# A change to a kernel

A Trainium2 kernel in raw Bass. Each change is traced through the code before it is run; then its result is given, and at the end why.

## The inputs

The reference program's inputs, by name, type and shape:

~~~text
L0_attn_hidden_states: float32 [4, 512, 1024]
L0_attn_W_in: float32 [4096, 1024]
L0_attn_conv_w: float32 [2048, 4]
L0_attn_conv_b: float32 [2048]
L0_attn_Wx: float32 [96, 2048]
L0_attn_dt_ln_w: float32 [64]
L0_attn_b_ln_w: float32 [16]
L0_attn_c_ln_w: float32 [16]
L0_attn_Wdt: float32 [2048, 64]
L0_attn_dt_bias: float32 [2048]
L0_attn_A: float32 [2048, 16]
L0_attn_D_param: float32 [2048]
L0_attn_W_out: float32 [1024, 2048]
L0_ffn_W: float32 [1024, 1024]
L0_ffn_b: float32 [1024]
L0_ffn_A: float32 [64, 1024]
L0_ffn_B: float32 [1024, 64]
L0_ffn_gate_w: float32 [4, 1024]
L0_ffn_gate_b: float32 [4]
~~~

## The kernel

This version passes the check below. Parts that the changes do not touch are left out, as marked.

~~~python
from contextlib import ExitStack
import concourse.bass as bass
from concourse import mybir
F32 = mybir.dt.float32
F32R = mybir.dt.float32r
ALU = mybir.AluOpType
ACT = mybir.ActivationFunctionType
AX = mybir.AxisListType
P = 128
MIXER_EPS = 1e-6
LN_EPS = 1e-5
LORA_RANKS = (8, 16, 32, 64)
SOFTPLUS_CAP = 30.0
NSEQ, T, H, D, N, R = 4, 512, 1024, 2048, 16, 64
TT, HT, DT = T // P, H // P, D // P
GT = 4
NG = DT // GT
S = R + 2 * N
KC = 4
NR = len(LORA_RANKS)
WK = 4
IN_HEAD = range(DT)
def low_of(b, k):
    return ("x_low" if b else "x_first", (b, k))
UNITS = [(b, g, n) for b in range(NSEQ) for g in range(NG) for n in range(N)]
PER_SEQ = NG * N
BANKS, SCRATCH, RAW, SPLIT = 3, 4, 4, 4
DECAYS, TURNED, DRIVES = 3, 2, 3
ADDED = TT - 1
GATES_BEFORE = (4, 16, 8, 4)
TURN_FIRST, ADD_FIRST = 30, 4
ENGINES = ("PE", "DVE", "ACT", "POOL", "SP")
class Once:
    def __init__(self, engine):
        self.engine, self.reached = engine, {}
    def wait_ge(self, semaphore, value):
        if self.reached.get(id(semaphore), 0) < value:
            self.engine.wait_ge(semaphore, value)
            self.reached[id(semaphore)] = value
class Plan:
    DELAY = {"PE": 0.25, "DVE": 0.13, "ACT": 0.13, "POOL": 0.15, "SP": 2.0}
    def __init__(self):
        self.pieces, self.work = {}, {e: [] for e in ENGINES}
        self.count, self.total = {}, {}
        self.pools = {"bank": BANKS, "scratch": SCRATCH, "raw": RAW, "split": SPLIT}
        self.place, self.before, self.prior = {}, {}, {}
        self.weights = []
    def put(self, engine, due, us, stage, key, needs=(), take=(), give=(), spare=0, kb=0):
        assert (stage, key) not in self.pieces, (stage, key)
        self.pieces[stage, key] = dict(engine=engine, due=due, us=us, name=(stage, key), needs=list(needs), take=list(take),
                                       give=list(give), spare=spare, kb=kb, order=len(self.pieces))
    def arrange(self):
        def e_of(name):
            return self.pieces[name]["engine"]
# ... lines 55 to 116 left out
def make_plan():
    plan = Plan()
    put = plan.put
    uses = {}
    def raw_weight(what, due, last, kb=256):
        n = uses[what] = uses.get(what, 0) + 1
        w = (what, n)
        plan.weights.append(dict(kind="raw", what=what, free=last, key=w))
        put("SP", due, 0.35, "raw_load", ("raw", w), take=[("raw", w)], kb=kb)
        return w
# ... lines 127 to 139 left out
    def split_product(stage, key, tile, due, needs, scratch):
        source, s = (lambda k: ("x1_low", (key[0], k))) if stage == "f_mm" else (lambda k: low_of(key[0], k)), key[0]
        for k in range(HT):
            if k % WK == 0:
                w, there = split_weight((tile, k // WK), due + k * 0.3, (stage, (*key, k + WK - 1)))
            put("PE", due + k * 0.3, 0.69, stage, (*key, k), [there, source(k), *(needs if k == 0 else [(stage, (*key, k - 1))])],
                take=[("bank", (stage, key))] if k == 0 else scratch if k == HT - 1 else [],
                give=[("split", w)] if k % WK == WK - 1 else [], spare=1 if k == 0 else 0)
    def products(b):
        return [(stage, (b, j, HT - 1)) for stage in ("u_mm", "g_mm") for j in range(DT)]
    def u_job(b, j, due):
        key = (b, j)
        split_product("u_mm", key, j, due, [], [("scratch", ("u", key))])
        put("ACT", due + 3, 0.69, "u_tap", key, [("u_mm", (b, j, HT - 1)), ("taps", 0)])
        put("DVE", due + 3.5, 2.18, "u_conv", key, [("u_tap", key)])
        put("ACT", due + 4, 0.53, "u_tanh", key, [("u_conv", key)])
        put("DVE", due + 4.5, 0.585, "u_silu", key, [("u_tanh", key)] + ([("o_mm", (b - 2, h, DT - 1)) for h in range(HT)] if b > 1 else []),
            give=[("bank", ("u_mm", key)), ("scratch", ("u", key))])
        return 8 * 0.69
    def g_job(b, j, due):
        key = (b, j)
        split_product("g_mm", key, DT + j, due, [], [("scratch", ("g", key))])
        put("ACT", due + 3, 0.5, "g_tanh", key, [("g_mm", (b, j, HT - 1))])
        put("DVE", due + 3.5, 0.57, "g_silu", key, [("g_tanh", key)], give=[("bank", ("g_mm", key))])
        put("SP", due + 4, 0.35, "g_store", key, [("g_silu", key)], give=[("scratch", ("g", key))], kb=256)
        return 8 * 0.69
    def ssm_job(b, due):
        whole = [("u_silu", (b, j)) for j in range(DT)]
        ws = [raw_weight(("w_x", i), due - 6, ("ssm_mm", (b, TT - 1)), 192) for i in range(DT // WK)]
        for tt in range(TT):
            put("PE", due + tt * 0.1, 3.6, "ssm_mm", (b, tt), whole + [("raw_load", ("raw", w)) for w in ws] if tt == 0 else
                [("ssm_mm", (b, tt - 1))], take=[("bank", ("ssm_mm", b))] if tt == 0 else [],
                give=[("raw", w) for w in ws] if tt == TT - 1 else [])
        put("ACT", due + 0.4, 0.5, "ssm_copy", b, [("ssm_mm", (b, TT - 1))] + ([("ssm_turn_b", b - 1)] if b else []) + (
            [("route_mask", b - 2)] if b > 1 else []), give=[("bank", ("ssm_mm", b))])
        put("DVE", due + 0.5, 3.0, "ssm_stat", b, [("ssm_copy", b)] + ([("ssm_turn_dt", b - 1)] if b else []) + (
            [("route_turn", b - 2)] if b > 1 else []))
        put("ACT", due + 0.6, 2.8, "ssm_sqrt", b, [("ssm_stat", b)])
        put("DVE", due + 0.7, 4.5, "ssm_norm", b, [("ssm_sqrt", b)])
        put("PE", due + 0.8, 0.45, "ssm_turn_dt", b, [("ssm_norm", b)], take=[("bank", ("ssm_turn_dt", b))])
        put("PE", due + 0.8, 0.45, "ssm_turn_b", b, [("ssm_norm", b)],
            take=[("bank", ("ssm_turn_b", b)), ("scratch", ("b_cols", b))])
        put("ACT", due + 0.9, 0.67, "dt_cols", b, [("ssm_turn_dt", b)] + ([("delta_mm", (b - 1, NG - 1, t)) for t in range(GT)] if b else []),
            give=[("bank", ("ssm_turn_dt", b))])
        put("ACT", due + 1.0, 0.67, "b_cols", b, [("ssm_turn_b", b)], give=[("bank", ("ssm_turn_b", b))])
        put("SP", due + 1, 0.35, "b_store", b, [("b_cols", b)], give=[("scratch", ("b_cols", b))], kb=32)
        return TT * 3.6 + 1.0
    def delta_job(b, g, half, due):
        tiles, old = (2 * half, 2 * half + 1), []
        if (b, g) >= (0, 2):
            b0, g0 = (b, g - 2) if g >= 2 else (b - 1, g + 2)
            old = [("decay", (UNITS.index((b0, g0, N - 1)), t)) for t in tiles] + [("du", (b0, g0))]
        beside = [("scan", (UNITS.index((b, g - 1, 4 * half + 1)), 0))] if g else []
        for t in tiles:
            key = (b, g, t)
            put("PE", due, 1.0, "delta_mm", key, [("dt_cols", b), *old, *beside, *[("delta_mm", (b, g, t - 1))] * (t % 2)],
                take=[("bank", ("delta_mm", (b, g, x))) for x in tiles] if t % 2 == 0 else [])
            put("DVE", due + 0.6, 0.645, "d_min", key, [("delta_mm", key), *old])
        put("ACT", due + 0.9, 2.3, "d_exp", (b, g, half), [("d_min", (b, g, t)) for t in tiles])
        put("ACT", due + 0.9, 2.6, "d_ln", (b, g, half), [("d_exp", (b, g, half))])
        for t in tiles:
            put("DVE", due + 1.2, 0.655, "d_max", (b, g, t), [("d_ln", (b, g, half))], give=[("bank", ("delta_mm", (b, g, t)))])
    def y_job(b, g, t, due):
        key, last = (b, g, t), UNITS.index((b, g, N - 1))
        put("SP", due - 3, 0.35, "g_load", key, [("g_store", (b, g * GT + t)), ("drive", last)],
            take=[("scratch", ("y", key))], spare=1, kb=256)
        put("PE", due, 0.45, "y_turn", key, [("add", (last, tt)) for tt in range(ADDED)] + [("sum", last)],
            take=[("bank", ("y_turn", key))])
        put("DVE", due + 0.3, 0.655, "y_skip", key, [("y_turn", key), ("du", (b, g))], give=[("bank", ("y_turn", key))])
        put("POOL", due + 2, 1.23, "y_gate", key, [("g_load", key), ("y_skip", key)], give=[("scratch", ("y", key))])
    def turn_back(name, s, h, due, needs):
        key = (s, h)
        product = ("bank", (name + "_mm", key))
        put("ACT", due, 0.56, name + "_copy", key, needs, give=[product])
        put("PE", due + 1, 0.45, name + "_turn", key, [(name + "_copy", key)], take=[("bank", (name + "_turn", key))],
            give=[("scratch", (name, key))])
        put("DVE", due + 1.5, 0.585, name + "_add", key, [(name + "_turn", key), ("rows_load", s)] + (
            [("x1_turn", (s, i)) for i in range(HT)] if name == "f" else []), give=[("bank", (name + "_turn", key))])
        return 0.45
    def out_job(s, h, due):
        key = (s, h)
        for k in range(DT):
            last = ("o_mm", (s, h, k | (WK - 1)))
            if k % WK == 0:
                w = raw_weight(("w_out", h, k // WK), due + 0.4 * k - 4, last)
            put("PE", due + 0.4 * k, 0.86, "o_mm", (s, h, k), [("raw_load", ("raw", w))] + (
                [("o_mm", (s, h, k - 1))] if k else [("y_gate", (s, j // GT, j % GT)) for j in range(DT)]),
                take=[("bank", ("o_mm", key))] if k == 0 else [("scratch", ("o", key))] if k == DT - 1 else [],
                give=[("raw", w)] if k % WK == WK - 1 else [], spare=1 if k == 0 else 0)
        return DT * 0.86 + turn_back("o", s, h, due + 6.5, [("o_mm", (s, h, DT - 1))])
    def ffn_job(s, h, due):
        split_product("f_mm", (s, h), 2 * DT + h, due, [("route_mm", (s, TT - 1))], [])
        put("PE", due + 3, 0.53, "f_lora", (s, h), [("lora_cols", s), ("f_mm", (s, h, HT - 1))], take=[("scratch", ("f", (s, h)))])
        return 8 * 0.69 + 0.53 + turn_back("f", s, h, due + 3.5, [("f_lora", (s, h))])
    def norm(name, s, due):
        added = [("o_add" if name == "ln1" else "f_add", (s, h)) for h in range(HT)]
        for i in range(TT):
            put("DVE", due + 0.1 * i, 1.4, name + "_stats", (s, i), added)
        put("DVE", due + 0.5, 0.3, name + "_var", s, [(name + "_stats", (s, i)) for i in range(TT)] + (
            [("ln1_norm", (s, TT - 1))] if name == "ln2" else [("ln2_norm", (s - 1, TT - 1))] if s else []))
        put("ACT", due + 0.6, 2.8, name + "_sqrt", s, [(name + "_var", s)])
        put("DVE", due + 0.7, 0.5, name + "_shift", s, [(name + "_sqrt", s)])
        for i in range(TT):
            put("ACT", due + 0.8 + 0.1 * i, 1.1, name + "_norm", (s, i), [(name + "_shift", s)])
    def x1_job(s, h, due):
        key = (s, h)
        old = products(s + 1) if s + 1 < NSEQ else [("f_mm", (s - 1, i, HT - 1)) for i in range(HT)]
        put("PE", due, 0.45, "x1_turn", key, [("ln1_norm", (s, TT - 1)), *old], take=[("bank", ("x1_turn", key))])
        put("ACT", due + 0.3, 0.59, "x1_high", key, [("x1_turn", key), *old])
        put("DVE", due + 0.6, 0.585, "x1_low", key, [("x1_high", key)], give=[("bank", ("x1_turn", key))])
        return 0.45
    def route_job(s, due):
        ws = [raw_weight(("route", i), due - 5, ("route_mm", (s, TT - 1)), 136) for i in range(HT // WK)]
        for tt in range(TT):
# ... lines 254 to 268 left out
    def beside(b):
        s, jobs = b - 1, []
        if 0 <= b < NSEQ:
            first = max(GATES_BEFORE[b], 8)
            jobs += [(5.5, lambda due, j=j: g_job(b, j, due)) for j in range(GATES_BEFORE[b], first)]
        if s >= 0:
            jobs += [(14.2, lambda due, h=h: out_job(s, h, due)) for h in range(HT)]
        if 0 <= b < NSEQ:
            jobs += [(5.5, lambda due, j=j: g_job(b, j, due)) for j in range(first, DT)]
        if s >= 0:
            jobs += [(4.0, lambda due: norm("ln1", s, due))]
            jobs += [(0.9, lambda due, h=h: x1_job(s, h, due)) for h in range(HT)]
            jobs += [(16.5, lambda due: route_job(s, due))]
            jobs += [(6.5, lambda due, h=h: ffn_job(s, h, due)) for h in range(HT)]
            jobs += [(0.0, lambda due: norm("ln2", s, due + 6))]
        if b + 1 < NSEQ:
            if b >= 0:
                jobs += [(4.0, lambda due: load_x(b + 1, due))]
            gates = GATES_BEFORE[b + 1] if b >= 0 else 0
            for j in range(DT):
                jobs += [(5.5, lambda due, j=j: u_job(b + 1, j, due))]
                jobs += [(5.5, lambda due, i=i: g_job(b + 1, i, due)) for i in range(j * gates // DT, (j + 1) * gates // DT)]
            jobs += [(20.0, lambda due: ssm_job(b + 1, due))]
            jobs += [(2.0, lambda due, half=half: delta_job(b + 1, 0, half, due)) for half in range(2)]
            jobs += [(5.5, lambda due, j=j: g_job(b + 1, j, due)) for j in range(gates, GATES_BEFORE[b + 1])]
        total, at = sum(cost for cost, _ in jobs), 0.0
        start, steps = (-150, 140) if b < 0 else (4 * PER_SEQ * b, 4 * PER_SEQ - 60)
        for cost, job in jobs:
            job(start + steps * at / total)
            at += cost
    def load_x(b, due):
        old = [("f_mm", (b - 2, h, HT - 1)) for h in range(HT)] if b > 1 else products(0) if b else []
        for k in range(HT):
            put("SP", due - 4 + 0.1 * k, 0.35, "raw_load", ("x", (b, k)), take=[("raw", (b, k))], kb=256)
            put("ACT", due + 0.1 * k, 0.62, "x_high", (b, k), [("raw_load", ("x", (b, k))), *old])
            put("POOL" if b else "DVE", due + 0.1 * k, 1.28 if b else 0.69, *low_of(b, k), [("x_high", (b, k))], give=[("raw", (b, k))])
    load_x(0, -200)
    put("SP", -185, 1.5, "consts", 0)
    put("DVE", -180, 0.5, "taps", 0, [("consts", 0)])
    put("SP", -20, 0.35, "rows_load", 0, kb=2048)
    for b in range(-1, NSEQ + 1):
        beside(b)
    for s in range(NSEQ):
        due = 4 * PER_SEQ * (s + 2) - 40
        put("SP", due, 0.35, "rows_store", s, [("ln2_norm", (s, TT - 1))], kb=2048)
        if s + 1 < NSEQ:
            put("SP", due + 1, 0.35, "rows_load", s + 1, [("rows_store", s)], kb=2048)
    for s, (b, g, n) in enumerate(UNITS):
        q = 4 * s
        put("SP", q - 10, 0.35, "fetch", s, [("b_store", b)] + ([("drive", s - 2)] if s > 1 else []), kb=256)
        if n == 0:
            put("POOL", q - 8.5, 4.95, "du", (b, g), [("d_max", (b, g, t)) for t in range(GT)] +
                [("u_silu", (b, g * GT + t)) for t in range(GT)] + ([("drive", s - 1)] if s else []))
# ... lines 322 to 332 left out
        for tt in range(TT):
# ... lines 334 to 344 left out
def build_mixer_ffn(nc, ins, out):
    x_rows, x_cols = ins["x_rows"], ins["x_cols"]
    plan = make_plan()
    place, before, count = plan.place, plan.before, plan.count
    with ExitStack() as ctx:
        def sbuf(name, shape, dtype=F32):
            return ctx.enter_context(nc.sbuf_tensor(name, shape, dtype))
        def psum(name, shape):
            return ctx.enter_context(nc.psum_tensor(name, shape, F32))
        def sem(name):
            return ctx.enter_context(nc.semaphore(name))
        b_rows_dram = nc.dram_tensor("b_rows", [NSEQ, N, T], F32, kind="Internal").ap()
        split_dram = nc.dram_tensor("w_split", [2 * DT + HT, HT // WK, P, 2, WK * P], F32, kind="Internal").ap()
        gates_dram = nc.dram_tensor("gates", [NSEQ, DT, P, T], F32, kind="Internal").ap()
        rows = sbuf("rows", [P, TT, H])
        cols_high = sbuf("cols_high", [P, HT, T], F32R)
        cols_low = sbuf("cols_low", [P, HT, T], F32R)
        raw = [sbuf(f"w_raw{i}", [P, WK * P]) for i in range(RAW)]
        split = [sbuf(f"w_split{i}", [P, 2, WK * P], F32R) for i in range(SPLIT)]
        chan = [sbuf(f"channels{i}", [P, DT, T]) for i in range(2)]
# ... lines 365 to 369 left out
        scratch = [sbuf(f"scratch{i}", [P, T]) for i in range(SCRATCH)]
# ... lines 371 to 398 left out
        banks = [psum(f"bank{i}", [P, T]) for i in range(BANKS)]
        state_banks = [psum(f"state_t{i}", [P, GT * P]) for i in range(TURNED)]
        decay = [psum(f"decay{i}", [P, T]) for i in range(DECAYS)]
        DMAS = ("raw_load", "w_load", "w_store", "g_store", "g_load", "rows_load", "rows_store", "b_store", "fetch", "consts")
        signal = {stage: sem(f"{stage}_done") for stage in plan.total if stage not in DMAS}
        raw_loaded = [sem(f"raw_loaded{i}") for i in range(RAW)]
        split_loaded = [sem(f"split_loaded{i}") for i in range(SPLIT)]
        split_stored = [sem(f"split_stored{i}") for i in range(SPLIT)]
        gate_stored = [sem(f"gate_stored{i}") for i in range(SCRATCH)]
        gate_loaded = [sem(f"gate_loaded{i}") for i in range(SCRATCH)]
        b_loaded = [sem(f"b_loaded{i}") for i in range(2)]
        rows_loaded, b_stored, out_stored, const_loaded = (
            sem("rows_loaded"), sem("b_stored"), sem("out_stored"), sem("const_loaded"))
        identity_zeroed, identity_made = sem("identity_zeroed"), sem("identity_made")
        vector_chain = sem("vector_chain")
        landed, stores, raised = {}, {}, {}
        for _, stage, key in plan.work["SP"]:
            if stage == "consts":
                continue
# ... lines 418 to 424 left out
                to, by = gate_stored[place["scratch", ("g", key)]], 16
            elif stage == "g_load":
                to, by = gate_loaded[place["scratch", ("y", key)]], 16
            elif stage == "fetch":
                to, by = b_loaded[key % 2], 16
            else:
                to, by = {"rows_load": rows_loaded, "b_store": b_stored, "rows_store": out_stored}[stage], 16
            raised[id(to)] = raised.get(id(to), 0) + by
            landed[stage, key] = (to, raised[id(to)])
        def read(s, tt):
            return done("add", (s, tt)) if tt < ADDED else done("scale", s)
        def done(stage, key):
            return landed[stage, key] if (stage, key) in landed else (signal[stage], count[stage, key])
# ... lines 438 to 443 left out
        CONSTS = 16 * len(consts)
# ... lines 445 to 451 left out
        def k_tiles(slot, cols=P):
            return slot[:, 0:WK * cols].rearrange("p (k m) -> p k m", k=WK)
        block = ctx.enter_context(nc.Block())
        @block.sync
        def _(engine):
            e = Once(engine)
            def load_consts():
                for dst, src in consts:
                    engine.dma_start(dst, src).then_inc(const_loaded, 16)
            for _, stage, key in plan.work["SP"]:
                if stage == "consts":
                    load_consts()
                elif stage == "raw_load":
# ... lines 465 to 478 left out
                        engine.dma_start(k_tiles(slot), ins["w_out"][h][:, i * WK:(i + 1) * WK, :]).then_inc(arrived, 16)
# ... lines 480 to 482 left out
                    else:
                        i = what[0][1]
                        both = k_tiles(slot, R + NR)
                        engine.dma_start(both[:, :, 0:R], ins["lora_a"][:, i * WK:(i + 1) * WK, :]).then_inc(arrived, 16)
                        engine.dma_start(both[:, :, R:R + NR], ins["gate_w"][:, i * WK:(i + 1) * WK, :]).then_inc(arrived, 16)
                elif stage == "w_store":
                    pair = split[place["split", key]]
                    e.wait_ge(*done("w_low", key))
                    engine.dma_start(split_dram[key[0]], pair[:, :, :].bitcast(F32)).then_inc(split_stored[place["split", key]], 16)
                elif stage == "w_load":
                    pair = split[place["split", key]]
# ... lines 494 to 500 left out
                elif stage == "g_store":
                    i = place["scratch", ("g", key)]
                    e.wait_ge(*done("g_silu", key))
                    engine.dma_start(gates_dram[key], scratch[i][:, :]).then_inc(gate_stored[i], 16)
                elif stage == "g_load":
                    b, g, t = key
# ... lines 507 to 511 left out
                elif stage == "b_store":
                    i = place["scratch", ("b_cols", key)]
                    e.wait_ge(*done("b_cols", key))
                    engine.dma_start(b_rows_dram[key, :, :], scratch[i][0:N, :]).then_inc(b_stored, 16)
                elif stage == "fetch":
                    b, g, n = UNITS[key]
                    e.wait_ge(*done("b_store", b))
                    if key > 1:
                        e.wait_ge(*done("drive", key - 2))
                    engine.dma_start(b_bcast[key % 2][:, :], b_rows_dram[b, n, :].partition_broadcast(P)).then_inc(b_loaded[key % 2], 16)
                elif stage == "rows_load":
                    if key:
                        e.wait_ge(*done("rows_store", key - 1))
                    engine.dma_start(rows[:, :, :], x_rows[key].rearrange("(a p) h -> p a h", p=P)).then_inc(rows_loaded, 16)
                elif stage == "rows_store":
                    e.wait_ge(*done("ln2_norm", (key, TT - 1)))
                    engine.dma_start(out[key].rearrange("(a p) h -> p a h", p=P), rows[:, :, :]).then_inc(out_stored, 16)
            for semaphore in [out_stored, b_stored, *gate_stored, *split_stored]:
                if id(semaphore) in raised:
                    e.wait_ge(semaphore, raised[id(semaphore)])
        @block.tensor
        def _(engine):
            e = Once(engine)
            def bank_of(stage, key):
                if before["bank", (stage, key)] is not None:
                    e.wait_ge(*done(*before["bank", (stage, key)]))
                return banks[place["bank", (stage, key)]]
            def turned(bank, tiles):
                for i, tile in enumerate(tiles):
                    last = engine.transpose(bank[0:tile.shape[1], i * P:(i + 1) * P], tile, identity[:, :])
                return last
            e.wait_ge(identity_made, 1)
            for _, stage, key in plan.work["PE"]:
# ... lines 545 to 551 left out
                    turned(state_banks[i % TURNED], [states[:, t, tt * P:(tt + 1) * P] for t in range(GT)]).then_inc(signal["turn"])
                elif stage in ("u_mm", "g_mm", "f_mm"):
                    b, j, k = key
                    bank = banks[place["bank", (stage, (b, j))]]
                    if k == 0:
                        bank_of(stage, (b, j))
                    if k == 0 and stage == "f_mm":
                        e.wait_ge(*done("route_mm", (b, TT - 1)))
                    w = slot_of[stage, (b, j, k | (WK - 1))]
                    e.wait_ge(*done("w_low" if w[1] <= kept_at[w[0]] else "w_load", w))
                    high, low = (k_tiles(split[place["split", w]][:, i, :]) for i in range(2))
                    e.wait_ge(*(done("x1_low", (b, k)) if stage == "f_mm" else done(*low_of(b, k))))
                    first, last = k == 0, k == HT - 1 and stage != "f_mm"
                    engine.matmul(bank[:, :], high[:, k % WK, :], cols_high[:, k, :], start=first, stop=False)
                    engine.matmul(bank[:, :], high[:, k % WK, :], cols_low[:, k, :], start=False, stop=False)
                    engine.matmul(bank[:, :], low[:, k % WK, :], cols_high[:, k, :], start=False, stop=last).then_inc(signal[stage])
                elif stage == "f_lora":
                    h = key[1]
                    half, col = h // (HT // 2), h % (HT // 2) * P
                    bank = banks[place["bank", ("f_mm", key)]]
                    e.wait_ge(*done("lora_cols", key[0]))
                    engine.matmul(bank[:, :], lora_b[half * R:(half + 1) * R, col:col + P],
                                  lora_cols[half * R:(half + 1) * R, :], start=False, stop=True).then_inc(signal["f_lora"])
                elif stage == "o_mm":
                    s, h, k = key
                    bank = banks[place["bank", ("o_mm", (s, h))]]
                    if k == 0:
                        bank_of("o_mm", (s, h))
                        for j in range(DT):
                            e.wait_ge(*done("y_gate", (s, j // GT, j % GT)))
                    w = raw_of["o_mm", (s, h, k | (WK - 1))][0]
                    e.wait_ge(*done("raw_load", ("raw", w)))
                    tile = k_tiles(raw[place["raw", w]])
                    engine.matmul(bank[:, :], tile[:, k % WK, :], chan[s % 2][:, k, :], start=(k == 0),
                                  stop=(k == DT - 1)).then_inc(signal["o_mm"])
                elif stage in ("o_turn", "f_turn"):
                    name = stage[0]
                    bank = bank_of(stage, key)
                    e.wait_ge(*done(name + "_copy", key))
                    cols = scratch[place["scratch", (name, key)]]
                    turned(bank, [cols[:, tt * P:(tt + 1) * P] for tt in range(TT)]).then_inc(signal[stage])
                elif stage == "y_turn":
                    b, g, t = key
                    bank = bank_of(stage, key)
                    for tt in range(ADDED):
                        e.wait_ge(*done("add", (UNITS.index((b, g, N - 1)), tt)))
                    e.wait_ge(*done("sum", UNITS.index((b, g, N - 1))))
                    turned(bank, [y_acc[:, tt, t * P:(t + 1) * P] for tt in range(TT)]).then_inc(signal["y_turn"])
                elif stage == "delta_mm":
# ... lines 601 to 605 left out
                    engine.matmul(bank[:, :], wdt[half * R:(half + 1) * R, col:col + P],
                                  dt_cols[half * R:(half + 1) * R, :], start=True, stop=True).then_inc(signal["delta_mm"])
                elif stage == "ssm_mm":
                    b, tt = key
# ... lines 610 to 615 left out
                    for k in range(DT):
                        w = raw_of["ssm_mm", (b, TT - 1)][k // WK]
                        e.wait_ge(*done("raw_load", ("raw", w)))
                        m = engine.matmul(dst[:, tt, :], chan[b % 2][:, k, tt * P:(tt + 1) * P],
                                          k_tiles(raw[place["raw", w]], S)[:, k % WK, :], start=(k == 0), stop=(k == DT - 1))
# ... lines 621 to 634 left out
                elif stage == "route_mm":
                    s, tt = key
                    C = R + NR
# ... lines 638 to 648 left out
                                              k_tiles(raw[place["raw", w]], C)[:, k % WK, :],
# ... lines 650 to 658 left out
        def _(engine):
            e = Once(engine)
            linked = 0
            for _, stage, key in plan.work["DVE"]:
# ... lines 663 to 703 left out
                elif stage == "u_silu":
# ... lines 705 to 707 left out
                    if b > 1:
                        for h in range(HT):
                            e.wait_ge(*done("o_mm", (b - 2, h, DT - 1)))
                    engine.scalar_tensor_tensor(chan[b % 2][:, j, :], bank[:, :], 1.0, conv[:, :], ALU.add, ALU.mult).then_inc(signal["u_silu"])
                elif stage == "g_silu":
                    bank, gate = banks[place["bank", ("g_mm", key)]], scratch[place["scratch", ("g", key)]]
                    e.wait_ge(*done("g_tanh", key))
                    engine.scalar_tensor_tensor(gate[:, :], gate[:, :], 1.0, bank[:, :], ALU.add, ALU.mult).then_inc(signal["g_silu"])
                elif stage == "d_min":
# ... lines 717 to 719 left out
                    if (b, g) >= (0, 2):
                        b0, g0 = (b, g - 2) if g >= 2 else (b - 1, g + 2)
                        e.wait_ge(*done("decay", (UNITS.index((b0, g0, N - 1)), t)))
                        e.wait_ge(*done("du", (b0, g0)))
                    engine.tensor_scalar(delta[:, g % 2, t, :], bank[:, :], dt_bias[:, j:j + 1], SOFTPLUS_CAP,
# ... lines 725 to 732 left out
                    j = g * GT + t
                    u, bank = chan[b % 2][:, j, :], banks[place["bank", ("y_turn", key)]]
                    e.wait_ge(*done("y_turn", key))
                    e.wait_ge(*done("du", (b, g)))
                    engine.scalar_tensor_tensor(u, u, d_param[:, j:j + 1], bank[:, :], ALU.mult, ALU.add).then_inc(signal["y_skip"])
                elif stage in ("o_add", "f_add"):
                    s, h = key
                    dst = rows[:, :, h * P:(h + 1) * P]
                    e.wait_ge(*done("rows_load", s))
                    e.wait_ge(*done(stage[0] + "_turn", key))
                    if stage == "f_add":
                        for h2 in range(HT):
                            e.wait_ge(*done("x1_turn", (s, h2)))
                    bank = banks[place["bank", (stage[0] + "_turn", key)]]
                    engine.tensor_tensor(dst, bank[:, :].rearrange("p (a q) -> p a q", a=TT), dst, ALU.add).then_inc(signal[stage])
                elif stage in ("ln1_stats", "ln2_stats"):
                    s, tt = key
                    for h in range(HT):
                        e.wait_ge(*done("o_add" if stage == "ln1_stats" else "f_add", (s, h)))
                    for i in range(H // 512):
                        engine.bn_stats(ln_stats[:, tt, i, :], rows[:, tt, i * 512:(i + 1) * 512]).then_inc(vector_chain)
                        linked += 1
                    e.wait_ge(vector_chain, linked)
                    engine.bn_aggr(ln_mv[:, tt, :], ln_stats[:, tt, :, :]).then_inc(signal[stage])
                elif stage in ("ln1_var", "ln2_var"):
# ... lines 758 to 760 left out
                    elif key:
                        e.wait_ge(*done("ln2_norm", (key - 1, TT - 1)))
                    engine.tensor_scalar(ln_rstd[:, :], ln_mv[:, :, 1], LN_EPS, None, ALU.add).then_inc(signal[stage])
                elif stage in ("ln1_shift", "ln2_shift"):
# ... lines 765 to 773 left out
                    engine.tensor_tensor(cols_low[:, k, :], raw[place["raw", key]][:, :], cols_high[:, k, :].bitcast(F32),
                                         ALU.subtract).then_inc(signal["x_first"])
# ... lines 776 to 778 left out
                    engine.tensor_tensor(cols_low[:, h, :], banks[place["bank", ("x1_turn", key)]][:, :],
                                         cols_high[:, h, :].bitcast(F32), ALU.subtract).then_inc(signal["x1_low"])
# ... lines 781 to 868 left out
        def _(engine):
            e = Once(engine)
            def scratch_of(holder):
                prior = before["scratch", holder]
                if prior is not None:
                    e.wait_ge(*done(*prior))
                return scratch[place["scratch", holder]]
            def products_done(b):
                for j in range(DT):
                    e.wait_ge(*done("u_mm", (b, j, HT - 1)))
                    e.wait_ge(*done("g_mm", (b, j, HT - 1)))
            for _, stage, key in plan.work["ACT"]:
# ... lines 881 to 966 left out
                    b, g, half = key
                    e.wait_ge(*done("d_exp", key))
                    for t in (2 * half, 2 * half + 1):
                        m = engine.activation(delta[:, g % 2, t, :], delta[:, g % 2, t, :], ACT.Ln, bias=1.0)
                    m.then_inc(signal["d_ln"])
                elif stage in ("o_copy", "f_copy"):
                    s, h = key
                    cols = scratch_of((stage[0], key))
                    e.wait_ge(*(done("o_mm", (s, h, DT - 1)) if stage == "o_copy" else done("f_lora", key)))
                    bias = 0.0 if stage == "o_copy" else ffn_b[:, h:h + 1]
                    engine.activation(cols[:, :], banks[place["bank", (stage[0] + "_mm", key)]][:, :], ACT.Identity,
                                      bias=bias).then_inc(signal[stage])
                elif stage in ("ln1_norm", "ln2_norm"):
                    s, tt = key
                    e.wait_ge(*done(stage[:3] + "_shift", s))
# ... lines 982 to 986 left out
                elif stage == "x1_high":
                    s, h = key
                    e.wait_ge(*done("x1_turn", key))
                    if s + 1 < NSEQ:
                        products_done(s + 1)
                    else:
                        for h2 in range(HT):
                            e.wait_ge(*done("f_mm", (s - 1, h2, HT - 1)))
                    engine.activation(cols_high[:, h, :], banks[place["bank", ("x1_turn", key)]][:, :], ACT.Copy).then_inc(signal["x1_high"])
                elif stage == "route_copy":
                    C = R + NR
                    e.wait_ge(*done("route_mm", (key, TT - 1)))
                    e.wait_ge(*done("ssm_turn_b", min(key + 1, NSEQ - 1)))
                    if key == NSEQ - 1:
                        e.wait_ge(*done("route_mask", key - 1))
# ... lines 1002 to 1006 left out
                elif stage == "lora_cols":
                    e.wait_ge(*done("route_turn", key))
                    if key:
                        for h in range(HT):
                            e.wait_ge(*done("f_lora", (key - 1, h)))
                    engine.activation(lora_cols[:, :], banks[place["bank", ("route_turn", key)]][:, :], ACT.Copy).then_inc(signal["lora_cols"])
                else:
# ... lines 1014 to 1052 left out
                    engine.tensor_tensor(y, y, gate[:, :], ALU.mult).then_inc(signal["y_gate"])
# ... lines 1054 to 1056 left out
                    engine.tensor_tensor(pair[:, 1, :], raw[place["raw", key]][:, :], pair[:, 0, :].bitcast(F32),
                                         ALU.subtract).then_inc(signal["w_low"])
# ... lines 1059 to 1061 left out
                    engine.tensor_tensor(cols_low[:, k, :], raw[place["raw", key]][:, :], cols_high[:, k, :].bitcast(F32),
                                         ALU.subtract).then_inc(signal["x_low"])
                else:
                    raise AssertionError(stage)
def kernel(**inputs):
# ... lines 1067 to 1069 left out
    P = 128
# ... lines 1071 to 1073 left out
    D = g["L0_attn_W_out"].shape[1]
    R = g["L0_attn_dt_ln_w"].shape[0]
    def lhs_tiles(w):
        m, k = w.shape
        return w.reshape(m // P, P, k // P, P).transpose(0, 3, 2, 1)
    def by_partition(v):
        return np.moveaxis(v.reshape(-1, P, *v.shape[1:]), 0, 1)
    def on_halves(w):
        return np.concatenate(np.split(w, 2, axis=1), axis=0)
# ... lines 1083 to 1086 left out
        "w_out": lhs_tiles(g["L0_attn_W_out"]),
# ... lines 1088 to 1106 left out
    ins = {k[3:]: nc.dram_tensor(k, v.shape, mybir.dt.from_np(v.dtype), kind="ExternalInput").ap()
           for k, v in arrays.items()}
    out = nc.dram_tensor("out", x.shape, F32, kind="ExternalOutput").ap()
# ... lines 1110 to 1113 left out
~~~

## The check

Each version is built for the chip and then run in the instruction-level simulator with its race detector on. The run must end, and the outputs must be finite and agree with the reference within bounds. A version can fail by a data race, a semaphore race, a deadlock, NaN or inf, wrong values, a read of memory that it has not written, or a refusal by the build. The simulator fills memory that was never written with NaN and refuses most reads of bytes that still belong to an earlier tile.

## Change 1, to the kernel above

~~~diff
--- before.py
+++ after.py
@@ -27,8 +27,9 @@
 BANKS, SCRATCH, RAW, SPLIT = 3, 4, 4, 4
 DECAYS, TURNED, DRIVES = 3, 2, 3
 ADDED = TT - 1
-GATES_BEFORE = (4, 16, 8, 4)
+GATES_BEFORE = (4, 16, 12, 12)
 TURN_FIRST, ADD_FIRST = 30, 4
+OUT_PARTS = [(range(DT),)] * (NSEQ - 1) + [(range(2 * GT), range(2 * GT, 3 * GT), range(3 * GT, DT))]
 ENGINES = ("PE", "DVE", "ACT", "POOL", "SP")
 class Once:
     def __init__(self, engine):
@@ -207,32 +208,30 @@
             take=[("bank", ("y_turn", key))])
         put("DVE", due + 0.3, 0.655, "y_skip", key, [("y_turn", key), ("du", (b, g))], give=[("bank", ("y_turn", key))])
         put("POOL", due + 2, 1.23, "y_gate", key, [("g_load", key), ("y_skip", key)], give=[("scratch", ("y", key))])
-    def turn_back(name, s, h, due, needs):
-        key = (s, h)
-        product = ("bank", (name + "_mm", key))
-        put("ACT", due, 0.56, name + "_copy", key, needs, give=[product])
+    def turn_back(name, key, due, needs):
+        put("ACT", due, 0.56, name + "_copy", key, needs, give=[("bank", (name + "_mm", key))])
         put("PE", due + 1, 0.45, name + "_turn", key, [(name + "_copy", key)], take=[("bank", (name + "_turn", key))],
             give=[("scratch", (name, key))])
-        put("DVE", due + 1.5, 0.585, name + "_add", key, [(name + "_turn", key), ("rows_load", s)] + (
-            [("x1_turn", (s, i)) for i in range(HT)] if name == "f" else []), give=[("bank", (name + "_turn", key))])
-        return 0.45
-    def out_job(s, h, due):
-        key = (s, h)
-        for k in range(DT):
+        put("DVE", due + 1.5, 0.585, name + "_add", key, [(name + "_turn", key), ("rows_load", key[0])] + (
+            [("x1_turn", (key[0], i)) for i in range(HT)] if name == "f" else []), give=[("bank", (name + "_turn", key))])
+    def out_job(s, h, part, due):
+        key, tiles = (s, h, part), OUT_PARTS[s][part]
+        for k in tiles:
             last = ("o_mm", (s, h, k | (WK - 1)))
             if k % WK == 0:
-                w = raw_weight(("w_out", h, k // WK), due + 0.4 * k - 4, last)
-            put("PE", due + 0.4 * k, 0.86, "o_mm", (s, h, k), [("raw_load", ("raw", w))] + (
-                [("o_mm", (s, h, k - 1))] if k else [("y_gate", (s, j // GT, j % GT)) for j in range(DT)]),
-                take=[("bank", ("o_mm", key))] if k == 0 else [("scratch", ("o", key))] if k == DT - 1 else [],
-                give=[("raw", w)] if k % WK == WK - 1 else [], spare=1 if k == 0 else 0)
-        return DT * 0.86 + turn_back("o", s, h, due + 6.5, [("o_mm", (s, h, DT - 1))])
+                w = raw_weight(("w_out", h, k // WK), due + 0.4 * (k - tiles[0]) - 4, last)
+            put("PE", due + 0.4 * (k - tiles[0]), 0.86, "o_mm", (s, h, k), [("raw_load", ("raw", w))] + (
+                [("o_mm", (s, h, k - 1))] if k > tiles[0] else [("y_gate", (s, j // GT, j % GT)) for j in tiles]),
+                take=[("bank", ("o_mm", key))] if k == tiles[0] else [("scratch", ("o", key))] if k == tiles[-1] else [],
+                give=[("raw", w)] if k % WK == WK - 1 else [], spare=1 if k == tiles[0] else 0)
+        turn_back("o", key, due + 0.4 * len(tiles), [("o_mm", (s, h, tiles[-1]))])
     def ffn_job(s, h, due):
-        split_product("f_mm", (s, h), 2 * DT + h, due, [("route_mm", (s, TT - 1))], [])
+        split_product("f_mm", (s, h), 2 * DT + h, due, [], [])
         put("PE", due + 3, 0.53, "f_lora", (s, h), [("lora_cols", s), ("f_mm", (s, h, HT - 1))], take=[("scratch", ("f", (s, h)))])
-        return 8 * 0.69 + 0.53 + turn_back("f", s, h, due + 3.5, [("f_lora", (s, h))])
+        turn_back("f", (s, h), due + 3.5, [("f_lora", (s, h))])
     def norm(name, s, due):
-        added = [("o_add" if name == "ln1" else "f_add", (s, h)) for h in range(HT)]
+        added = [("o_add", (s, h, part)) for h in range(HT) for part in range(len(OUT_PARTS[s]))] if name == "ln1" else [
+            ("f_add", (s, h)) for h in range(HT)]
         for i in range(TT):
             put("DVE", due + 0.1 * i, 1.4, name + "_stats", (s, i), added)
         put("DVE", due + 0.5, 0.3, name + "_var", s, [(name + "_stats", (s, i)) for i in range(TT)] + (
@@ -272,7 +271,8 @@
             first = max(GATES_BEFORE[b], 8)
             jobs += [(5.5, lambda due, j=j: g_job(b, j, due)) for j in range(GATES_BEFORE[b], first)]
         if s >= 0:
-            jobs += [(14.2, lambda due, h=h: out_job(s, h, due)) for h in range(HT)]
+            last = len(OUT_PARTS[s]) - 1
+            jobs += [(0.45 + 0.86 * len(OUT_PARTS[s][last]), lambda due, h=h: out_job(s, h, last, due)) for h in range(HT)]
         if 0 <= b < NSEQ:
             jobs += [(5.5, lambda due, j=j: g_job(b, j, due)) for j in range(first, DT)]
         if s >= 0:
@@ -291,8 +291,11 @@
             jobs += [(20.0, lambda due: ssm_job(b + 1, due))]
             jobs += [(2.0, lambda due, half=half: delta_job(b + 1, 0, half, due)) for half in range(2)]
             jobs += [(5.5, lambda due, j=j: g_job(b + 1, j, due)) for j in range(gates, GATES_BEFORE[b + 1])]
+        if 0 <= b < NSEQ and len(OUT_PARTS[b]) > 1:
+            jobs += [(0.45 + 0.86 * len(tiles), lambda due, h=h, part=part: out_job(b, h, part, due))
+                     for part, tiles in enumerate(OUT_PARTS[b][:-1]) for h in range(HT)]
         total, at = sum(cost for cost, _ in jobs), 0.0
-        start, steps = (-150, 140) if b < 0 else (4 * PER_SEQ * b, 4 * PER_SEQ - 60)
+        start, steps = (-150, 140) if b < 0 else (4 * PER_SEQ * b, 4 * PER_SEQ - 36)
         for cost, job in jobs:
             job(start + steps * at / total)
             at += cost
@@ -310,9 +313,10 @@
         beside(b)
     for s in range(NSEQ):
         due = 4 * PER_SEQ * (s + 2) - 40
-        put("SP", due, 0.35, "rows_store", s, [("ln2_norm", (s, TT - 1))], kb=2048)
+        for tt in range(TT):
+            put("SP", due, 0.35, "rows_store", (s, tt), [("ln2_norm", (s, tt))], kb=512)
         if s + 1 < NSEQ:
-            put("SP", due + 1, 0.35, "rows_load", s + 1, [("rows_store", s)], kb=2048)
+            put("SP", due + 1, 0.35, "rows_load", s + 1, [("rows_store", (s, tt)) for tt in range(TT)], kb=2048)
     for s, (b, g, n) in enumerate(UNITS):
         q = 4 * s
         put("SP", q - 10, 0.35, "fetch", s, [("b_store", b)] + ([("drive", s - 2)] if s > 1 else []), kb=256)
@@ -521,11 +525,13 @@
                     engine.dma_start(b_bcast[key % 2][:, :], b_rows_dram[b, n, :].partition_broadcast(P)).then_inc(b_loaded[key % 2], 16)
                 elif stage == "rows_load":
                     if key:
-                        e.wait_ge(*done("rows_store", key - 1))
+                        for tt in range(TT):
+                            e.wait_ge(*done("rows_store", (key - 1, tt)))
                     engine.dma_start(rows[:, :, :], x_rows[key].rearrange("(a p) h -> p a h", p=P)).then_inc(rows_loaded, 16)
                 elif stage == "rows_store":
-                    e.wait_ge(*done("ln2_norm", (key, TT - 1)))
-                    engine.dma_start(out[key].rearrange("(a p) h -> p a h", p=P), rows[:, :, :]).then_inc(out_stored, 16)
+                    s, tt = key
+                    e.wait_ge(*done("ln2_norm", key))
+                    engine.dma_start(out[s, tt * P:(tt + 1) * P, :], rows[:, tt, :]).then_inc(out_stored, 16)
             for semaphore in [out_stored, b_stored, *gate_stored, *split_stored]:
                 if id(semaphore) in raised:
                     e.wait_ge(semaphore, raised[id(semaphore)])
@@ -555,8 +561,6 @@
                     bank = banks[place["bank", (stage, (b, j))]]
                     if k == 0:
                         bank_of(stage, (b, j))
-                    if k == 0 and stage == "f_mm":
-                        e.wait_ge(*done("route_mm", (b, TT - 1)))
                     w = slot_of[stage, (b, j, k | (WK - 1))]
                     e.wait_ge(*done("w_low" if w[1] <= kept_at[w[0]] else "w_load", w))
                     high, low = (k_tiles(split[place["split", w]][:, i, :]) for i in range(2))
@@ -574,16 +578,18 @@
                                   lora_cols[half * R:(half + 1) * R, :], start=False, stop=True).then_inc(signal["f_lora"])
                 elif stage == "o_mm":
                     s, h, k = key
-                    bank = banks[place["bank", ("o_mm", (s, h))]]
-                    if k == 0:
-                        bank_of("o_mm", (s, h))
-                        for j in range(DT):
+                    part = [k in tiles for tiles in OUT_PARTS[s]].index(True)
+                    tiles = OUT_PARTS[s][part]
+                    bank = banks[place["bank", ("o_mm", (s, h, part))]]
+                    if k == tiles[0]:
+                        bank_of("o_mm", (s, h, part))
+                        for j in tiles:
                             e.wait_ge(*done("y_gate", (s, j // GT, j % GT)))
                     w = raw_of["o_mm", (s, h, k | (WK - 1))][0]
                     e.wait_ge(*done("raw_load", ("raw", w)))
                     tile = k_tiles(raw[place["raw", w]])
-                    engine.matmul(bank[:, :], tile[:, k % WK, :], chan[s % 2][:, k, :], start=(k == 0),
-                                  stop=(k == DT - 1)).then_inc(signal["o_mm"])
+                    engine.matmul(bank[:, :], tile[:, k % WK, :], chan[s % 2][:, k, :], start=(k == tiles[0]),
+                                  stop=(k == tiles[-1])).then_inc(signal["o_mm"])
                 elif stage in ("o_turn", "f_turn"):
                     name = stage[0]
                     bank = bank_of(stage, key)
@@ -736,7 +742,7 @@
                     e.wait_ge(*done("du", (b, g)))
                     engine.scalar_tensor_tensor(u, u, d_param[:, j:j + 1], bank[:, :], ALU.mult, ALU.add).then_inc(signal["y_skip"])
                 elif stage in ("o_add", "f_add"):
-                    s, h = key
+                    s, h = key[:2]
                     dst = rows[:, :, h * P:(h + 1) * P]
                     e.wait_ge(*done("rows_load", s))
                     e.wait_ge(*done(stage[0] + "_turn", key))
@@ -748,7 +754,10 @@
                 elif stage in ("ln1_stats", "ln2_stats"):
                     s, tt = key
                     for h in range(HT):
-                        e.wait_ge(*done("o_add" if stage == "ln1_stats" else "f_add", (s, h)))
+                        if stage == "ln2_stats":
+                            e.wait_ge(*done("f_add", (s, h)))
+                        for part in range(len(OUT_PARTS[s]) if stage == "ln1_stats" else 0):
+                            e.wait_ge(*done("o_add", (s, h, part)))
                     for i in range(H // 512):
                         engine.bn_stats(ln_stats[:, tt, i, :], rows[:, tt, i * 512:(i + 1) * 512]).then_inc(vector_chain)
                         linked += 1
@@ -970,9 +979,9 @@
                         m = engine.activation(delta[:, g % 2, t, :], delta[:, g % 2, t, :], ACT.Ln, bias=1.0)
                     m.then_inc(signal["d_ln"])
                 elif stage in ("o_copy", "f_copy"):
-                    s, h = key
+                    s, h = key[:2]
                     cols = scratch_of((stage[0], key))
-                    e.wait_ge(*(done("o_mm", (s, h, DT - 1)) if stage == "o_copy" else done("f_lora", key)))
+                    e.wait_ge(*(done("o_mm", (s, h, OUT_PARTS[s][key[2]][-1])) if stage == "o_copy" else done("f_lora", key)))
                     bias = 0.0 if stage == "o_copy" else ffn_b[:, h:h + 1]
                     engine.activation(cols[:, :], banks[place["bank", (stage[0] + "_mm", key)]][:, :], ACT.Identity,
                                       bias=bias).then_inc(signal[stage])
~~~

### Trace

1. The diff, in order.
 - `GATES_BEFORE` becomes (4, 16, 12, 12). It moves `g_job`s.
 - `OUT_PARTS`: one part (k 0..15) for s = 0..2; for s = 3 the parts are k 0..7, 8..11, 12..15.
 - `turn_back` and `out_job`: keys become (s, h, part) for bank, scratch, copy, turn and add.
 - `ffn_job` and PE: f_mm no longer needs `route_mm`.
 - `norm`, `ln1_stats`: wait for every part's `o_add`.
 - `beside`: last part in the old place, early parts of s = 3 at the end of `beside(3)`; steps 4*64-36.
 - `rows_store`: four DMAs per sequence, keys (s, tt), all on `out_stored`. `rows_load` waits for each.
 - PE `o_mm`, DVE `o_add`, ACT `o_copy`: new keys.

2. Does every gate tile still run exactly once? For b = 0: 0..3 in `beside(-1)`, then 4..7 and 8..15. For b = 1: all 16 in `beside(0)`. For b = 2 and 3: 0..11 one call earlier, `range(12, 12)` is empty, then `range(first, DT)` gives 12..15. `products(b)` still finds all 16. Closed.

3. Do the lambdas bind the right values? `last` and `s` are fixed within one `beside` call, and `job(...)` is called in that same call; `h`, `part` and `j` are defaults. In `beside(4)`, s = 3 and last = 2; `beside(3)` adds parts 0 and 1. All 24 jobs of s = 3 exist once.

4. o_mm for s = 3. First trip k = 0: bank taken, y_gate tiles 0..7 awaited, `start=True`. k = 7: `stop=True`, scratch taken. k = 8: part 1, new bank, tiles 8..11 awaited, start. k = 12..15: likewise. Each matmul reads only `chan[1][:, k, :]` whose `y_gate` was awaited. `k | 3` stays inside its part because the bounds are 8, 12 and 16. `o_copy` waits for `OUT_PARTS[s][key[2]][-1]`, that is 7, 11 or 15. For f_copy the conditional never evaluates `key[2]`. `u_silu` waits on o_mm (b-2, h, 15) with b-2 at most 1, which is a single-part sequence.

5. Three `o_add`s now update the same rows slice on DVE. Is part 1's read ordered after part 0's write? The Trainium skill (VectorE) says the DRAIN does not make a same-engine read-after-write safe, and no direct wait on `o_add(3, h, 0)` was added. The indirect path: `o_add(3, h, 1)` waits for `o_turn(3, h, 1)` on PE, eight out jobs later by due time. Each job takes two banks out of three, and `bank_of` makes PE wait on the giver of the last holder. These givers include `o_add`s, and VectorE is strict FIFO. Sixteen takes over three banks make reuse of the old bank, or a wait on later DVE work, very likely. The exact order lies in `arrange`, which is left out. This is a small remaining doubt.

6. Is the rows buffer free for the early `o_add`s? They wait for `rows_load` 3, which waits for the stores of s = 2, each after `ln2_norm(2, tt)`. An `o_turn` may hold a bank meanwhile, but ln2 takes no bank and the ffn jobs of s = 2 carry earlier dues. A bank cycle is not visible; `arrange` is left out.

7. Removed wait: `e.wait_ge(*done("route_mm", (b, TT - 1)))`. `x_high` of b = s+2 overwrites the columns after f_mm(s, all h), while route_mm(s) also reads them. Could route_mm still be pending? Each f_mm bank is released by `f_copy`, which waits for `f_lora`, which waits for `lora_cols`, then `route_turn`, then route_mm. With eight products over three banks, f_mm(s, 7) cannot be issued before some `f_lora(s, ·)` on PE, so route_mm precedes it, and matmuls complete in program order. Closed. f_mm keeps `spare=1` at k = 0, which leaves a bank for routing; route_job's own takes are left out in part.

8. ln1_stats waits for all parts; for s < 3 the range length is 1. ln2_stats waits for f_add only. Closed.

9. `rows_store`: `ln2_norm` key (s, tt) is the writer of `rows[:, tt, :]`; out slice [128, 1024] matches the source. Data is right. The semaphore: each DMA gives +16 to `out_stored`, so `landed` for s = 0 is 16, 32, 48, 64. Nothing on SP waits for one store before issuing the next, so up to four are in flight, each 512 KB against a 1.1 us gap between norms.

10. Then `rows_load` 1 runs
 `for tt in range(TT): e.wait_ge(*done("rows_store", (key - 1, tt)))`
 and emits waits at 16, 32, 48 and 64, because `Once` drops only values already reached. Can the wait at 16 be met by different increments? The Trainium skill (DMA) says completion is not FIFO per issuing engine, and that with two DMAs in flight on one semaphore the later one's engine increments can fill the count. So 16 can be made from any of the four stores; 32 and 48 likewise. Only 64 is definite. The memory itself is safe, since 64 follows before the load is issued, but the three intermediate waits are ambiguous.

11. Did such a wait exist before? `raw_load` of the route weights puts two DMAs on `arrived`, with `landed` computed in left-out lines; `const_loaded` has one total, `CONSTS`; gates, split and b buffers have a semaphore per slot; rows had one store per sequence. No printed wait takes an intermediate value of overlapping DMAs. The new ones appear at s = 0, 1 and 2.

12. The end wait uses `raised`, 256 = 12 earlier stores (192) plus four (64). Definite.

13. Weighing. Values, keys and buffer lifetimes close. The first fault met is the wait on `out_stored` at 16 before `rows_load` 1, with four unordered increments that can meet it; it is present on every schedule. Behind it, as possible only, stand the `o_add` chain of step 5 and a plan cycle. The forecast is a semaphore race, uncertain only in whether same-queue DMA increments count as unordered.

Verdict before the run: it fails with a semaphore race (chance of passing: 40 in 100).

### Result

The version failed with a semaphore race.

~~~text
SemaphoreRace: SP (I-937) waits for semaphore $193 out_stored >= 16, which can be met by SP (I-918) (incremented it to 16) and also by SP (I-924) (incremented it to 64): on hardware the wait may pass after either.
~~~

## Trying a fix

Steps 9 and 10 found this fault: SP's wait for `out_stored` >= 16 can be met by I-918 or by I-924, whose count of 64 is the sequence's full total. This repair waits only for that total, whatever order the plan gives the stores.

~~~diff
--- before.py
+++ after.py
@@ -526,6 +526,5 @@
                 elif stage == "rows_load":
                     if key:
-                        for tt in range(TT):
-                            e.wait_ge(*done("rows_store", (key - 1, tt)))
+                        e.wait_ge(out_stored, max(done("rows_store", (key - 1, tt))[1] for tt in range(TT)))
                     engine.dma_start(rows[:, :, :], x_rows[key].rearrange("(a p) h -> p a h", p=P)).then_inc(rows_loaded, 16)
                 elif stage == "rows_store":
~~~

The waits become 64, 128 and 192, each needing every increment issued so far. The next sequence's stores follow their own `rows_load`, so their increments are ordered after the wait. The load still follows all four stores, and no semaphore is added. The remaining risk is a fault the first one hid: the unguarded `o_add` chain of step 5 on `rows`, or a cycle in the left-out plan. The bank reuse probably orders the adds. Chance of passing: 83 in 100.

The patched version passed the check.

The run confirms that waits for the totals 64, 128 and 192 pass the check; a chip was not tried. The patch removes the wait that the message reports and the others like it: no wait below a sequence's total is left. They were redundant beside the wait for the total, so the patch only quiets the check; it mends no data fault that a chip would meet. `rows_load` starts under the same condition as before, and the four separate stores stay, so nothing is given up. The printed lines show no other such wait. No other hidden fault showed in this run.

## Why change 1 failed

An increment that a wait does not count is safe when it is ordered after the wait, or after the increments that the wait counts. The later stores of a sequence are issued before the wait for 16, and nothing orders their completion after the first store's, so neither holds and the wait is a race. Before the change, each sequence had one store, and the next store came after the wait for it.

On a chip the early waits could pass wrongly, but nothing uses the buffer between them. The wait for 64 needs all four stores' full increments before `rows` is overwritten. By the code, the data is safe and only the checker objects; a chip run is not run.

The trace in hindsight. The forecast was right, and by the reported cause. Step 10 decided it: "16 can be made from any of the four stores", with only 64 definite. The gate ranges of step 2, the 24 jobs of step 3, the values 16 to 64 of step 9 and the final 256 of step 12 all recount.

Steps 5 and 6 lean on the left-out `arrange`, and step 7's remark on `spare=1` does too. The patched version keeps the `o_add` lines of step 5, `OUT_PARTS` and `GATES_BEFORE` as the change set them, and it passed. So no race or bank cycle showed in its plan. The doubt about same-queue DMA increments is settled by the message: the checker counts them as unordered.

To carry over. When one DMA is split into several on a shared semaphore, check each wait for a value below the group's total: a transfer that the wait does not count can supply part of it, unless its increment is ordered after the wait or after the increments that the wait counts. Ask the same of a wait for the total, about increments from outside the group. A later wait for the total may keep the data safe, but it does not make the earlier waits definite.
